# A change to a kernel

A Trainium2 kernel in raw Bass. Each change is traced through the code before it is run; then its result is given, and at the end why.

## The inputs

From the reference program:

~~~python
kernel_name = 'mk_seq_postln_d1_jaxref_r8_4b2c8f'
~~~

The reference program's inputs, by name, type and shape:

~~~text
L0_attn_hidden: float32 [4, 1024, 128]
L0_attn_norm1_w: float32 [128]
L0_attn_norm2_w: float32 [128]
L0_attn_g_wq: float32 [128, 128]
L0_attn_g_kv_down: float32 [128, 32]
L0_attn_g_k_up: float32 [32, 32]
L0_attn_g_v_up: float32 [32, 32]
L0_attn_g_wo: float32 [128, 128]
L0_attn_l_wq: float32 [128, 128]
L0_attn_l_wk: float32 [128, 32]
L0_attn_l_wv: float32 [128, 32]
L0_attn_l_wo: float32 [128, 128]
L0_ffn_sg_w: float32 [256, 128]
L0_ffn_su_w: float32 [256, 128]
L0_ffn_sd_w: float32 [128, 256]
L0_ffn_router_w: float32 [8, 128]
L0_ffn_routing_bias: float32 [8]
L0_ffn_wg: float32 [8, 256, 128]
L0_ffn_wu: float32 [8, 256, 128]
L0_ffn_wd: float32 [8, 128, 256]
~~~

## The kernel

This version passes the check below. Parts that the changes do not touch are left out, as marked.

~~~python
import math
from contextlib import ExitStack
import concourse.bass as bass
from concourse import mybir
F32 = mybir.dt.float32
U32 = mybir.dt.uint32
F16 = mybir.dt.float16
ALU = mybir.AluOpType
ACT = mybir.ActivationFunctionType
AX = mybir.AxisListType
P = 128
D = 128
# ... lines 13 to 19 left out
TILES = B * TPB
WINDOW = 32
CT = 4
CN = CT * P
CHUNKS = TILES // CT
# ... lines 25 to 28 left out
EXPERTS = 8
FF = 256
# ... lines 31 to 37 left out
BANK = 512
def nth(steps, name):
    return steps.index(name) + 1
LAYERS = 2
SLOT_COLS = 2 * BANK
RING_SLOTS = 2
PROB_SLOTS = 6
# ... lines 45 to 62 left out
SHARES = 3
FINAL = SHARES - 1
SHARE_CHUNKS = (4, 2, 2)
SHARE_TILES = tuple(CT * n for n in SHARE_CHUNKS)
TILES_SO_FAR = tuple(sum(SHARE_TILES[:n + 1]) for n in range(SHARES))
SHARE_FIRST = (0,) + TILES_SO_FAR[:-1]
POSITIONS = 2 * TILES + EXPERTS
# ... lines 70 to 137 left out
FILLED = {0: (1, 0), 1: (1, 1), 3: (2, 0)}
FILL_PAIRS = [c * CT // 2 + pair for c in FILLED for pair in range(CT // 2)]
# ... lines 140 to 144 left out
class Steps:
    def __init__(self, engine, steps, semaphore, value):
        self.engine, self.steps, self.semaphore, self.value = engine, steps, semaphore, value
    def __call__(self, name, instruction, *operands):
        before = self.value(nth(self.steps, name) - 1)
        if not isinstance(before, int) or before:
            self.engine.wait_ge(self.semaphore, before)
        instruction(*operands).then_inc(self.semaphore, 1)
def picked(part, name):
    return nth(P_DVE[part], name)
# ... lines 155 to 167 left out
def choose(dve, st, v, part, p_dve, ranked, stage):
    step = Steps(dve, P_DVE[part], p_dve, lambda n: n)
# ... lines 170 to 174 left out
    prob, is_, place, pick1, others, pick2, picks, slot = (
        v[n][:, 0:tiles, :] for n in ("prob", "is_", "place", "pick1", "others", "pick2", "picks", "slot"))
    top1, first, top2, total, slot1, slot2 = (
# ... lines 178 to 180 left out
    index, marked, table, base = st["index"], st["marked"], st["table"], v["base"]
# ... lines 182 to 214 left out
        step("earlier", dve.tensor_copy, slot, ranked[0])
    if stage == "scan":
        for n, shift in enumerate(SHIFTS[part]):
# ... lines 218 to 249 left out
        for n, shift in enumerate(END_SHIFTS[part]):
# ... lines 251 to 263 left out
        step("place", dve.scalar_tensor_tensor, block, block, start[:, 0:1], st["numbers"][:, 0:positions], ALU.add, ALU.add)
# ... lines 265 to 286 left out
    order, step, local = [], FIRST_STEP, iter((1, b, qt) for b in range(B) for qt in range(TPB))
# ... lines 288 to 312 left out
def attention_layers(nc, st):
    x, ident, ident_half, band = (st[k] for k in ("x", "ident", "ident_half", "band"))
# ... lines 315 to 322 left out
    for n, (tile, kt, pair, step) in enumerate(order):
# ... lines 324 to 330 left out
    for when, _, _, tile, _ in weighed_in:
# ... lines 332 to 365 left out
    before = {}
    for q in sorted(range(QTILES), key=first_weighed.get):
        before[q] = next((p for p in sorted(range(QTILES), key=first_weighed.get, reverse=True)
                          if bank_of[p] == bank_of[q] and first_weighed[p] < first_weighed[q]), None)
# ... lines 370 to 378 left out
        return PREPARE_SMALL if chunk in SMALL else PREPARE_FIRST if chunk == (0, 0, CT) else PREPARE_LOCAL if chunk[0] else PREPARE
# ... lines 380 to 384 left out
        for chunk, start in zip(CHUNK_ORDER, starts):
# ... lines 386 to 417 left out
    for chunk, start in zip(CHUNK_ORDER, starts):
# ... lines 419 to 428 left out
    for first, entries in ((starts[-1], FILL), (slot_step[N - LAST_LOCALS], FILL_END)):
# ... lines 430 to 435 left out
    with ExitStack() as ctx:
        def sb(name, shape, dt=F32):
            return ctx.enter_context(nc.sbuf_tensor(name, shape, dt))
        def ps(name, shape, dt=F32):
            return ctx.enter_context(nc.psum_tensor(name, shape, dt))
        def sem(name):
            return ctx.enter_context(nc.semaphore(name))
        def two(name, shape, dt=F32):
# ... lines 444 to 454 left out
        def scores_at(n, at_col, width):
            first = n % RING_SLOTS * SLOT_COLS + at_col
            return ps_s[:, first:first + width]
        def probs_at(n, at_col, width):
            first = n % PROB_SLOTS * SLOT_COLS + at_col
# ... lines 460 to 484 left out
        fill_gates, fill_silus, fill_ups, fill_hiddens, fill_downs, fill_moves, fill_adds = (
            sem(n) for n in ("fill_gates", "fill_silus", "fill_ups", "fill_hiddens", "fill_downs", "fill_moves", "fill_adds"))
        by_head = pairs[:].rearrange("p t s g i d -> p (t s g) i d")
        scored, exped, shut, banded, weighed = (sem(n) for n in ("scored", "exped", "shut", "banded", "weighed"))
        sums_turned, inverses, heads_ready, heads_turned, y_ready, added = (
            sem(n) for n in ("sums_turned", "inverses", "heads_ready", "heads_turned", "y_ready", "added"))
        squared, summed, logged, inverted = (sem(n) for n in ("squared", "summed", "logged", "inverted"))
        xn_ready, xt_turned, xt_ready, projected, rope, roped_ready = (
            sem(n) for n in ("xn_ready", "xt_turned", "xt_ready", "projected", "rope", "roped_ready"))
        head_squared, head_logged, head_inverted, norm, split, paired, turned, parts_out = (
            sem(n) for n in ("head_squared", "head_logged", "head_inverted", "norm", "split", "paired",
                             "turned", "parts_out"))
        values_out, keys_out = (sem(n) for n in ("values_out", "keys_out"))
        rows_cleared = sem("rows_cleared")
        r_loaded, r_dve, r_powered, r_turned, r_moved, r_logits, route_made = (
            sem(n) for n in ("r_loaded", "r_dve", "r_powered", "r_turned", "r_moved", "r_logits",
                             "route_made"))
        p_dve, p_exped, p_ranked = (st[n] for n in ("p_dve", "p_exped", "p_ranked"))
# ... lines 503 to 505 left out
        values_zeroed, blocks_zeroed, values_cleared, band_made, cleared = (
            sem(n) for n in ("values_zeroed", "blocks_zeroed", "values_cleared", "band_made", "cleared"))
# ... lines 508 to 531 left out
        def fill_tokens(n):
            first = FILL_PAIRS[n] * 2 % CT
# ... lines 534 to 569 left out
        def _(sp):
# ... lines 571 to 573 left out
            for name in ("weights", "w_router", "bias", "constants", "ids"):
                source = st["expert_ins"][name]
                sp.dma_start(st[name][:], source if len(source.shape) > 1 else source.partition_broadcast(P)
# ... lines 577 to 608 left out
        def _(pool):
            newest, sent = [], [0] * FINAL
# ... lines 611 to 624 left out
            def scale(chunk, k):
# ... lines 626 to 628 left out
                pool.tensor_tensor(xn[:, 0:n, :], x[:, tiles_of(chunk), :], rstd[:, 0:n].unsqueeze(2).to_broadcast([P, n, D]),
# ... lines 630 to 652 left out
            def spread_keys(chunk, k):
# ... lines 654 to 658 left out
                for part in range(FINAL):
# ... lines 660 to 681 left out
            def repeat_band():
# ... lines 683 to 689 left out
                repeat(band, BANK, half_band[:], 2 * REP, 2 * KEYS)
# ... lines 691 to 704 left out
            def make_route():
                pool.memset(half[:], -0.5).then_inc(route_made, 1)
                pool.memset(st["ones"][:], 1.0).then_inc(route_made, 1)
                pool.memset(st["earlier"][:], 1.0).then_inc(route_made, 1)
# ... lines 709 to 716 left out
                pool.affine_select(out=st["earlier"][:], in_=st["earlier"][:], compare_op=ALU.is_gt, fill=0.0, base=0,
                                   pattern=[[1, P]], channel_multiplier=-1).then_inc(route_made, 1)
                pool.wait_ge(route_made, ROUTE_MADE)
            def route_power(chunk, k):
                pool.wait_ge(r_dve, route_value(k, "var_eps"))
                pool.tensor_tensor(r_rstd[:], r_rstd[:], half[:, 0:CT], ALU.pow).then_inc(r_powered, 1)
                issued(r_powered, k + 1)
            def send(chunk, k, i):
                part = chosen_after[k]
                if i == 0:
                    pool.wait_ge(rows_cleared, 16 * ROWS_CLEARED)
                    pool.wait_ge(route_made, ROUTE_MADE)
                    pool.wait_ge(p_dve[part], picked(part, "index2"))
                    pool.wait_ge(r_dve, route_value(k, TOKEN))
                t, n = SHARE_FIRST[part] + i // 2, i % 2
                pool.indirect_dma_start(
                    st["x_rows"], bass.IndirectOffsetOnAxis(ap=st["index"][:, t, n:n + 1], axis=0), st["marked"][:, t, :], None
# ... lines 734 to 744 left out
            def fill_added(n):
                pool.wait_ge(fill_moves, n + 1)
                if not n:
                    pool.wait_ge(st["dispatched"][0], 16 * 2 * SHARE_TILES[0])
# ... lines 749 to 769 left out
        def _(act):
# ... lines 771 to 783 left out
            def zero(to, semaphore):
                act.activation(to.rearrange("p (n d) -> p n d", d=P), ident[:].unsqueeze(1).to_broadcast([P, to.shape[1] // P, P]),
# ... lines 786 to 801 left out
            def route_move(chunk, k):
                act.wait_ge(r_turned, k + 1)
                if k in FILLED:
                    act.wait_ge(weighed, batch_weighed(0, FILLED[k][0]))
# ... lines 806 to 812 left out
            def fill_gated(n):
# ... lines 814 to 818 left out
                act.activation(fill_gated_to[n % FILL_BUFFERS], of[:, 0:BANK], ACT.Silu).then_inc(fill_silus, 1)
                act.activation(fill_up_to[n % FILL_BUFFERS], of[:, BANK:], ACT.Copy).then_inc(fill_ups, 1)
# ... lines 821 to 829 left out
        def _(dve):
# ... lines 831 to 839 left out
            def sum_squares(chunk, k):
# ... lines 841 to 844 left out
                dve.tensor_scalar(mean[:, of], mean[:, of], 1.0 / D, RMS_EPS, ALU.mult, ALU.add).then_inc(summed, 1)
# ... lines 846 to 914 left out
            def move_parts(chunk, k, j):
# ... lines 916 to 925 left out
                first, width = (c + 2 * j) * P, min(2, size_of(chunk) - 2 * j) * P
                dve.tensor_copy(qs[b % QUERY_BATCHES][:, :, first:first + width], side_parts(chunk, j)[:, :, 0:width]).then_inc(parts_out, 1)
# ... lines 928 to 966 left out
            def route_step(k):
                return Steps(dve, R_STEPS, r_dve, lambda n, k=k: k * len(R_STEPS) + n)
# ... lines 969 to 974 left out
            def route_stats(chunk, k):
                for t in range(CT):
                    route_step(k)(f"stats{t}", dve.bn_stats, r_stats[:, t, :], x[:, tiles_of(chunk).start + t, :])
            def route_moments(chunk, k):
                for t in range(CT):
                    route_step(k)(f"moments{t}", dve.bn_aggr, r_moments[:, t, :], r_stats[:, t, :])
                route_step(k)("var_eps", dve.tensor_scalar, r_rstd[:], r_moments[:, :, 1], LN_EPS, None, ALU.add)
# ... lines 982 to 987 left out
            def route_bias(chunk, k):
# ... lines 989 to 992 left out
                first = k * CT - SHARE_FIRST[part]
                route_step(k)("logit", dve.tensor_tensor, choice["logits"][part][:, first:first + CT, :], side_logits(chunk),
                              st["bias"][:].unsqueeze(1).to_broadcast([P, CT, EXPERTS]), ALU.add)
            def choose_stage(chunk, k, stage):
# ... lines 997 to 1003 left out
                choose(dve, st, choice, part, p_dve[part], ranked, stage)
# ... lines 1005 to 1010 left out
        def _(pe):
            side_free = [None] * SIDES
            open_tiles = []
            def warm(*place):
                products, bank = WARM.get(place, (0, None))
# ... lines 1016 to 1025 left out
            def turn_tokens(chunk, k):
# ... lines 1027 to 1029 left out
                for t in range(size_of(chunk)):
                    last = pe.transpose(side_tokens(chunk)[:, t * P:(t + 1) * P], xn[:, t, :], ident[:])
# ... lines 1032 to 1059 left out
            def route_turn(chunk, k):
# ... lines 1061 to 1063 left out
                for t in range(CT):
                    last = pe.transpose(side_route(chunk)[:, t * P:(t + 1) * P], x[:, tiles_of(chunk).start + t, :], ident[:])
# ... lines 1066 to 1075 left out
            def choose_rank(chunk, k):
# ... lines 1077 to 1079 left out
                picks = choice["picks"][:, 0:SHARE_TILES[part], :]
                pe.wait_ge(p_dve[part], picked(part, "picks"))
                take_side(bank_for[chunk, "choose_rank"], p_dve[part], picked(part, "earlier"))
                pe.matmul(side_ranks(chunk)[:, 0], st["earlier"][:], picks, start=True, stop=True)
                pe.matmul(side_ranks(chunk)[:, 1], st["ones"][:], picks, start=True, stop=True).then_inc(p_ranked[part], 1)
            def score(n):
# ... lines 1086 to 1096 left out
                if layer:
                    blocks = key_blocks(qt)
                    for m, (kb, at_query, width, at_col) in enumerate(blocks):
                        first = qt * P + at_query
                        last = pe.matmul(scores_at(n, at_col, REP * width).rearrange("p (r q) -> p r q", r=REP),
                                         kd[b % 2][:, kb, :], qs[b % QUERY_BATCHES][:, :, first:first + width], start=True,
# ... lines 1103 to 1105 left out
                for j in range(2):
                    g = 2 * pair + j
                    rows = slice(g * KEYS, (g + 1) * KEYS)
                    last = pe.matmul(scores_at(n, j * BANK, BANK).rearrange("p (r q) -> p r q", r=REP),
# ... lines 1110 to 1112 left out
            def weigh(w):
# ... lines 1114 to 1147 left out
                for g in range(GROUPS):
                    last = pe.matmul(bank[g * VW:(g + 1) * VW, :, :], va[b % VALUE_BATCHES][:, kt, g, :],
                                     probs_at(n + g // 2, g % 2 * BANK, BANK).rearrange("p (r q) -> p r q", q=P),
# ... lines 1151 to 1166 left out
            def fill_down(n):
# ... lines 1168 to 1173 left out
                for t in range(2):
                    for f in range(2):
                        at_col = 2 * FF + f * D
                        last = pe.matmul(fill_sums(n)[:, t, :], hidden[:, f, t, :], weights[:, at_col:at_col + D], start=f == 0,
# ... lines 1178 to 1191 left out
PAIRS = POSITIONS // 2
# ... lines 1193 to 1196 left out
SHARED_FIRST = [8, 9, 10, 11]
SHARED_LAST = [j for j in range(TILES // 2) if j not in SHARED_FIRST + FILL_PAIRS]
SEQUENCE = ([("shared", j) for j in SHARED_FIRST] + [("routed", m) for m in range(PAIRS)] + [("shared", j) for j in SHARED_LAST])
ROUTED_AT = {m: n for n, (kind, m) in enumerate(SEQUENCE) if kind == "routed"}
SHARED_AT = {j: n for n, (kind, j) in enumerate(SEQUENCE) if kind == "shared"}
MARKED_AT = {ROUTED_AT[m] + 2: m // GROUP for m in range(0, PAIRS, GROUP)}
LATE_BEGIN = 0
LATE_MOMENTS = 2
LATE_SHIFT = 4
LATE_TOKENS = {5: (0, 2), 6: (2, 5), 7: (5, 8)}
LATE_TURNS = (8, 9)
LOGITS_AT = 10
LATE_EXP_AT = 10
FINAL_SENDS = 9
# ... lines 1211 to 1221 stand in the diff
STEPS = range(0, len(SEQUENCE) + 7)
def expert_phase(nc, ins, out, st):
    x, ident, weights, choice = (st[k] for k in ("x", "ident", "weights", "choice"))
    index, table, x_rows, dispatched = (st[k] for k in ("index", "table", "x_rows", "dispatched"))
    late = slice(LATE * CT, CHUNKS * CT)
# ... lines 1227 to 1232 stand in the diff
    with ExitStack() as ctx:
        def sb(name, shape, dt=F32):
            return ctx.enter_context(nc.sbuf_tensor(name, shape, dt))
        def ps(name, shape, dt=F32):
            return ctx.enter_context(nc.psum_tensor(name, shape, dt))
        def sem(name):
            return ctx.enter_context(nc.semaphore(name))
        x_in = sb("x_in", [P, LATE_TILES, D])
        choice["past"] = sb("past", [P, SHARE_POSITIONS[FINAL] * LISTS[FINAL]])
        tokens_t = sb("tokens_t", [P, TILES, P])
        acc = sb("acc", [P, TILES, D])
# ... lines 1244 to 1248 left out
        y = [sb(f"y{m}", [P, 2, D]) for m in range(PAIRS)]
        to_row, of_weight = sb("to_row", [P, PAIRS, 2], U32), sb("of_weight", [P, PAIRS, 2])
        is_first = sb("is_first", [P, GROUP, 2])
        chosen_y = [sb(f"chosen_y{f}", [P, CT, 2, D]) for f in range(CHUNKS)]
        result = [sb(f"result{p}", [P, CT, D]) for p in range(RESULTS)]
        stats = [sb(f"stats{f}", [P, CT, 6]) for f in range(CHUNKS)]
        moments = [sb(f"moments{f}", [P, CT, 2]) for f in range(CHUNKS)]
        rstd, shift = ([sb(f"{n}{f}", [P, CT]) for f in range(CHUNKS)] for n in ("rstd", "shift"))
        l_stats, l_moments = sb("l_stats", [P, LATE_TILES, 6]), sb("l_moments", [P, LATE_TILES, 2])
        l_rstd, l_shift = (sb(n, [P, LATE_TILES]) for n in ("l_rstd", "l_shift"))
        y_rows = nc.dram_tensor("y_rows", [2 * TILES * P + 2 * EXPERTS * P, D], F32).ap()
        ps_gu = [ps(f"ps_gu{p}", [P, 2, 2 * FF]) for p in range(2)]
# ... lines 1261 to 1267 stand in the diff
        rows_loaded = [sem(f"rows_loaded{p}") for p in range(RING)]
        marks_read = sem("marks_read")
        y_sent = [sem(f"y_sent{half}") for half in range(2)]
        rows_turned, rows_moved, tokens_turned, tokens_moved = (
            sem(n) for n in ("rows_turned", "rows_moved", "tokens_turned", "tokens_moved"))
        gates, silus, hiddens, h_turned, h_moved, downs, y_out = (
# ... lines 1274 to 1279 stand in the diff
        def after(engine, semaphore, value):
            if value > 0:
                engine.wait_ge(semaphore, value)
        def part_of(m):
            return sum(m >= end for end in SHARE_PAIRS)
        def half_of(m):
            return int(m >= EARLY_PAIRS)
        def chunk(c):
            return slice(c * CT, (c + 1) * CT)
        def routed(n):
            return SEQUENCE[n][0] == "routed"
        def routed_before(n):
            return sum(kind == "routed" for kind, _ in SEQUENCE[:max(n, 0)])
        def gate(n):
            return ps_gu[n % 2][:, :, 0:FF] if routed(n) else ps_gu[n % 2][:, 0].rearrange("p (t f) -> p t f", f=FF)
        def up(n):
            return ps_gu[n % 2][:, :, FF:] if routed(n) else ps_gu[n % 2][:, 1].rearrange("p (t f) -> p t f", f=FF)
        def beside(n):
            return n > ROUTED_AT[PAIRS - 1] and n % 2 == 1
        def y_of(n):
# ... lines 1300 to 1305 stand in the diff
        block = ctx.enter_context(nc.Block())
        @block.sync
        def _(sp):
            sp.dma_start(x_in[:], st["hidden_tiles"][:, late, :]).then_inc(x_loaded, 16)
            def load_chosen(half):
                sp.wait_ge(y_sent[half], 16 * 2 * (PAIRS - EARLY_PAIRS if half else EARLY_PAIRS))
                for f in [f for f in GATHERED_AT if (f >= SHARE_CHUNKS[0]) == bool(half)]:
                    of = y_rows[2 * f * CN:2 * (f + 1) * CN, :].rearrange("(t p k) d -> p t k d", p=P, k=2)
                    sp.dma_start(chosen_y[f][:], of).then_inc(chosen[f], 16)
            row_at = [sp.alloc_register(f"row{k}") for k in range(2 * GROUP)]
            for m in range(PAIRS):
                if m % GROUP == 0:
                    after(sp, p_dve[part_of(m)], picked(part_of(m), "row"))
                    sp.load(row_at, st["row_table"][0:1, 2 * m:2 * (m + GROUP)])
                    first_rows = [sp.snap(r, min_val=0, max_val=(X_BLOCKS - 1) * P) for r in row_at]
                if m == 0 or m in SHARE_PAIRS:
                    sp.wait_ge(dispatched[part_of(m)], 16 * 2 * SHARE_TILES[part_of(m)])
# ... lines 1323 to 1330 left out
            for p in range(RESULTS):
                sp.wait_ge(out_stored[p], 16 * CHUNKS // RESULTS)
        @block.gpsimd
        def _(pool):
            def late_power():
                pool.wait_ge(l_dve, nth(LATE_STEPS, "var_eps"))
                pool.tensor_tensor(l_rstd[:], l_rstd[:], st["half"][:], ALU.pow).then_inc(l_powered, 1)
            def dispatch():
                pool.wait_ge(p_dve[FINAL], picked(FINAL, "index2"))
                pool.wait_ge(l_tokens, LATE_TILES)
                for t in range(SHARE_FIRST[FINAL], TILES):
                    for k in range(2):
                        pool.indirect_dma_start(
                            x_rows, bass.IndirectOffsetOnAxis(ap=index[:, t, k:k + 1], axis=0), st["marked"][:, t, :], None
                        ).then_inc(dispatched[FINAL], 16)
            def send_y(m):
                pool.wait_ge(y_out, ROUTED_AT[m] + 1)
                for t in range(2):
                    pool.indirect_dma_start(
# ... lines 1350 to 1356 stand in the diff
                    t, k = SHARE_FIRST[1] + i // 2, i % 2
                    pool.indirect_dma_start(
                        x_rows, bass.IndirectOffsetOnAxis(ap=index[:, t, k:k + 1], axis=0), st["marked"][:, t, :], None
                    ).then_inc(dispatched[1], 16)
            dispatch_rest()
            late_power()
            for m in range(PAIRS):
# ... lines 1364 to 1368 left out
            for f in results:
                if f not in FILLED:
                    power(f)
        @block.scalar
        def _(act):
            def silu(n):
                act.wait_ge(gates, n + 1)
                after(act, hiddens, n - 1)
                act.activation(gated[n % 2][:], gate(n), ACT.Silu).then_inc(silus, 1)
            def move_rows(m):
                act.wait_ge(rows_turned, m + 1)
                after(act, gates, ROUTED_AT[m] - 1)
                act.activation(rows_t[m % 2][:], ps_x[:, 0:2, :], ACT.Copy).then_inc(rows_moved, 1)
            def move_tokens(c):
                act.wait_ge(tokens_turned, TURNED.index(c) + 1)
                act.activation(tokens_t[:, chunk(c), :], ps_x[:], ACT.Copy).then_inc(tokens_moved, 1)
            def move_hidden(n):
                act.wait_ge(h_turned, SEQUENCE[n][1] + 1)
                after(act, downs, n - 1)
                act.activation(hidden_t[n % 2][:], ps_h[:], ACT.Copy).then_inc(h_moved, 1)
            def store_result(f):
                place = results.index(f)
                act.wait_ge(f_result, CT * (place + 1))
                act.dma_start(out.rearrange("b (t p) d -> p (b t) d", p=P)[:, chunk(f), :], result[place % RESULTS][:]
# ... lines 1393 to 1402 stand in the diff
                for t in range(begin, end):
                    of = x[:, LATE * CT + t, :]
                    act.activation(of, of, ACT.Identity, bias=l_shift[:, t:t + 1], scale=l_rstd[:, t:t + 1]).then_inc(l_tokens, 1)
            for c in turned_at(-1):
                move_tokens(c)
            for step in STEPS:
                if step < len(SEQUENCE):
                    silu(step)
                    if step + 1 < len(SEQUENCE) and routed(step + 1):
                        move_rows(SEQUENCE[step + 1][1])
                if 0 <= step - 1 < len(SEQUENCE) and routed(step - 1):
# ... lines 1414 to 1418 left out
                if step == LATE_EXP_AT:
                    act.wait_ge(l_dve, nth(LATE_STEPS, "logit"))
                    act.activation(choice["logits"][FINAL][:], choice["logits"][FINAL][:], ACT.Exp, scale=-1.0).then_inc(p_exped[FINAL], 1)
                for f in [f for f, when in END_AT.items() if when + END_STEPS[f] == step]:
                    normed(f)
                    store_result(f)
        @block.vector
        def _(dve):
# ... lines 1427 to 1437 stand in the diff
                dve.wait_ge(silus, n + 1)
                if routed(n):
                    after(dve, h_turned, routed_before(n - 1))
                    to = hidden[n % 2][:]
                else:
                    after(dve, downs, n - 1)
                    to = hidden_t[n % 2][:].rearrange("p f t n -> p f (t n)")
                dve.tensor_tensor(to, up(n), gated[n % 2][:], ALU.mult).then_inc(hiddens, 1)
            def move_y(n):
                dve.wait_ge(downs, n + 1)
                kind, m = SEQUENCE[n]
                if kind == "routed":
                    dve.wait_ge(marks_read, len(MARKS) * (m // GROUP + 1))
                    dve.tensor_tensor(y[m][:], y_of(n), of_weight[:, m, :].unsqueeze(2).to_broadcast([P, 2, D]), ALU.mult
                                      ).then_inc(y_out, 1)
                    return
                c = m * 2 // CT
                if c in IN_TIME:
                    dve.wait_ge(f_dve[c], nth(END, "second"))
                base = acc if c in IN_TIME else x
                pair = slice(2 * m, 2 * m + 2)
                dve.tensor_tensor(acc[:, pair, :], base[:, pair, :], y_of(n), ALU.add).then_inc(y_out, 1)
                if c in IN_TIME:
                    dve.wait_ge(y_out, n + 1)
                    end_pair(c, m % 2)
            def read_marks(g):
                pairs = slice(g * GROUP, (g + 1) * GROUP)
                step = Steps(dve, MARKS, marks_read, lambda n: g * len(MARKS) + n)
                for m in range(g * GROUP, (g + 1) * GROUP):
                    dve.wait_ge(rows_loaded[m % RING], 32 * (m // RING + 1))
                if g * GROUP in SHARE_PAIRS:
                    part = part_of(g * GROUP)
                    dve.wait_ge(p_dve[part], picked(part, "weights_at"))
                of = rows[:, g * GROUP % RING:g * GROUP % RING + GROUP, :, :]
                step("is_first", dve.tensor_tensor, is_first[:], of[:, :, :, FIRST_EXPERT],
                     choice["expert"][:, 2 * g * GROUP:2 * (g + 1) * GROUP].rearrange("p (m t) -> p m t", t=2), ALU.is_equal)
                step("to_row", dve.scalar_tensor_tensor, to_row[:, pairs, :], is_first[:], -1.0, of[:, :, :, TO_ROW], ALU.mult,
                     ALU.add)
                step("gain", dve.tensor_tensor, is_first[:], is_first[:], of[:, :, :, GAIN_AT], ALU.mult)
                step("weight", dve.tensor_tensor, of_weight[:, pairs, :], is_first[:], of[:, :, :, WEIGHT], ALU.add)
# ... lines 1478 to 1485 stand in the diff
            for n in STEPS:
                if n < len(SEQUENCE):
                    multiply(n)
                if n in MARKED_AT:
                    read_marks(MARKED_AT[n])
                if 0 <= n - LAST < len(SEQUENCE):
                    move_y(n - LAST)
                if n == LATE_BEGIN:
                    dve.wait_ge(x_loaded, 16)
                    late_step()("sum", dve.tensor_tensor, x[:, late, :], x[:, late, :], x_in[:], ALU.add)
                    for t in range(LATE_TILES):
                        late_step()(f"stats{t}", dve.bn_stats, l_stats[:, t, :], x[:, LATE * CT + t, :])
                if n == LATE_MOMENTS:
                    for t in range(LATE_TILES):
                        late_step()(f"moments{t}", dve.bn_aggr, l_moments[:, t, :], l_stats[:, t, :])
                    late_step()("var_eps", dve.tensor_scalar, l_rstd[:], l_moments[:, :, 1], LN_EPS, None, ALU.add)
                if n == LATE_SHIFT:
                    dve.wait_ge(l_powered, 1)
                    late_step()("shift", dve.scalar_tensor_tensor, l_shift[:], l_moments[:, :, 0], -1.0, l_rstd[:], ALU.mult, ALU.mult)
                if n == LOGITS_AT:
                    dve.wait_ge(l_logits, 1)
                    late_step()("logit", dve.tensor_tensor, choice["logits"][FINAL][:], ps_r[:, 0],
                                st["bias"][:].unsqueeze(1).to_broadcast([P, LATE_TILES, EXPERTS]), ALU.add)
                for part, stage in [(part, stage) for part, at in PICK_AT.items() for stage, when in at.items() if when == n]:
                    if stage == "prob":
                        dve.wait_ge(p_exped[part], 1)
# ... lines 1512 to 1520 stand in the diff
                    end_step(f)("var_eps", dve.tensor_scalar, rstd[f][:], moments[f][:, :, 1], LN_EPS, None, ALU.add)
                for f in [f for f, when in END_AT.items() if when + END_STEPS[f] - 1 == n]:
                    dve.wait_ge(f_rstd, powers.index(f) + 1)
                    end_step(f)("shift", dve.scalar_tensor_tensor, shift[f][:], moments[f][:, :, 0], -1.0, rstd[f][:], ALU.mult,
                                ALU.mult)
        @block.tensor
        def _(pe):
# ... lines 1528 to 1532 left out
            def load_weights(m):
                if m in SHARE_PAIRS:
                    pe.wait_ge(p_dve[part_of(m)], picked(part_of(m), "table"))
# ... lines 1536 to 1539 left out
            def gate_up(n):
                kind, m = SEQUENCE[n]
                if kind == "routed":
                    pe.wait_ge(rows_moved, m + 1)
                else:
                    pe.wait_ge(tokens_moved, TURNED.index(2 * m // CT) + 1)
                after(pe, hiddens, n - 1)
                if kind == "routed":
                    for t, e in enumerate(weights_at[m]):
                        last = pe.matmul(ps_gu[n % 2][:, t, :], rows_t[m % 2][:, t, :], weights[:, bass.ds(e, 2 * FF)],
                                         start=True, stop=True)
                else:
                    for f in range(2 * FF // P):
                        last = pe.matmul(ps_gu[n % 2][:, f // 2, f % 2 * 2 * P:(f % 2 + 1) * 2 * P],
                                         weights[:, f * P:(f + 1) * P], tokens_t[:, 2 * m:2 * m + 2, :], start=True, stop=True)
                last.then_inc(gates, 1)
            def turn_hidden(n):
                pe.wait_ge(hiddens, n + 1)
                after(pe, h_moved, SEQUENCE[n][1])
                for t in range(2):
                    for f in range(2):
                        last = pe.transpose(ps_h[:, f, t, :], hidden[n % 2][:, t, f * P:(f + 1) * P], ident[:])
                last.then_inc(h_turned, 1)
            def turn_rows(m):
                pe.wait_ge(rows_loaded[m % RING], 32 * (m // RING + 1))
                side_free()
                side_moved["rows"] = (rows_moved, m + 1)
                for t in range(2):
                    last = pe.transpose(ps_x[:, t, :], rows[:, m % RING, t, 0:D], ident[:])
                last.then_inc(rows_turned, 1)
            def turn_tokens(c):
                side_free()
                side_moved["tokens"] = (tokens_moved, TURNED.index(c) + 1)
                for t in range(CT):
                    last = pe.transpose(ps_x[:, t, :], x[:, c * CT + t, :], ident[:])
                last.then_inc(tokens_turned, 1)
            def down(n):
                kind, m = SEQUENCE[n]
                if kind == "routed":
                    pe.wait_ge(h_moved, m + 1)
                else:
                    pe.wait_ge(hiddens, n + 1)
                after(pe, y_out, y_before(n) + 1)
                if beside(n):
                    pe.wait_ge(h_moved, PAIRS)
                y_to = y_of(n)
                for t in range(2):
                    for f in range(2):
                        at_col = 2 * FF + f * D
                        of = weights[:, bass.ds(weights_at[m][t] + at_col, D)] if kind == "routed" else \
# ... lines 1590 to 1595 stand in the diff
                if n < len(SEQUENCE):
                    gate_up(n)
                    if n + 1 < len(SEQUENCE) and routed(n + 1):
                        turn_rows(SEQUENCE[n + 1][1])
                if 0 <= n - 1 < len(SEQUENCE) and routed(n - 1):
                    turn_hidden(n - 1)
                if 0 <= n - LAST < len(SEQUENCE):
                    down(n - LAST)
                for part in [part for part, at in PICK_AT.items() if at.get("weights", -2) + 1 == n]:
                    pe.wait_ge(p_dve[part], picked(part, "picks"))
                    picks = choice["picks"][:, 0:SHARE_TILES[part], :]
                    pe.matmul(ps_r[:, 1], st["earlier"][:], picks, start=True, stop=True)
                    pe.matmul(ps_r[:, 2], st["ones"][:], picks, start=True, stop=True).then_inc(p_ranked[part], 1)
                if n == LOGITS_AT:
                    pe.wait_ge(tokens_moved, TURNED.index(CHUNKS - 1) + 1)
                    for t in range(LATE_TILES):
                        last = pe.matmul(ps_r[:, 0, t, :], tokens_t[:, LATE * CT + t, :], st["w_router"][:], start=True,
                                         stop=True)
                    last.then_inc(l_logits, 1)
                for c in turned_at(n):
                    if c >= LATE:
                        pe.wait_ge(l_tokens, CT * (c - LATE + 1))
# ... lines 1618 to 1623 stand in the diff
        up = ctx.enter_context(nc.sbuf_tensor("up", [32, 2 * KV], F32))
        ps_w = ctx.enter_context(nc.psum_tensor("ps_w", [P, 2 * KV], F32))
        latent_loaded, made, folded = (ctx.enter_context(nc.semaphore(n)) for n in ("latent_loaded", "made", "folded"))
        block = ctx.enter_context(nc.Block())
        first = [
            (st["norm_w"][0][:], ins["norm1_w"].rearrange("(p a) -> p a", a=1)),
            (st["wall"][0][:, 0:D], ins["g_wq"]),
# ... lines 1631 to 1634 left out
        second = [
# ... lines 1636 to 1642 left out
        def _(sp):
# ... lines 1644 to 1647 left out
            for to, of in second:
                sp.dma_start(to, of).then_inc(st["local_loaded"], 16)
        @block.scalar
        def _(act):
            for to, of in first:
                act.dma_start(to, of).then_inc(st["global_loaded"], 16)
        @block.gpsimd
        def _(pool):
            for m in ("ident", "ident_half", "zeros"):
# ... lines 1657 to 1660 left out
            for m, value in (("ident", 1.0), ("ident_half", 1.0)):
# ... lines 1662 to 1669 left out
        def _(dve):
            dve.wait_ge(folded, 1)
            dve.tensor_copy(st["wall"][0][:, D:PROJ], ps_w[:]).then_inc(folded, 1)
            dve.wait_ge(folded, 2)
def program(nc, ins, out):
    with ExitStack() as ctx:
        def sb(name, shape, dt=F32):
            return ctx.enter_context(nc.sbuf_tensor(name, shape, dt))
        st = {
            "marked": sb("marked", [P, TILES, ROW]),
            "ident": sb("ident", [P, P]), "ident_half": sb("ident_half", [P, P], F16),
# ... lines 1681 to 1684 left out
            "wo": [sb(f"wo{n}", [P, D]) for n in range(2)],
# ... lines 1686 to 1689 left out
        st.update(
            weights=sb("weights", [P, (1 + EXPERTS) * WEIGHTS]),
            constants=sb("constants", [P, CONSTANTS]),
            **{n: [ctx.enter_context(nc.semaphore(f"{n}{part}")) for part in range(SHARES)] for n in ("p_dve", "p_exped", "p_ranked")},
            expert_ins=ins, global_loaded=ctx.enter_context(nc.semaphore("global_loaded")),
            x_second=ctx.enter_context(nc.semaphore("x_second")), local_loaded=ctx.enter_context(nc.semaphore("local_loaded")), x_loaded=[ctx.enter_context(nc.semaphore(f"x_in_batch{b}")) for b in range(B)],
            choice=choice_tiles(sb), half=sb("half", [P, SHARE_TILES[FINAL]]),
            x=st["marked"][:, :, 0:D], ids=sb("ids", [P, TILES]), index=sb("index", [P, TILES, 2], U32),
            table=sb("table", [P, POSITIONS], U32), row_table=sb("row_table", [P, POSITIONS], U32), earlier=sb("earlier", [P, P]), ones=sb("ones", [P, P]),
            dispatched=[ctx.enter_context(nc.semaphore(f"dispatched{part}")) for part in range(SHARES)],
            x_rows=nc.dram_tensor("x_rows", [X_BLOCKS * P, ROW], F32).ap(),
            w_router=sb("w_router", [P, EXPERTS]), bias=sb("bias", [P, EXPERTS]),
# ... lines 1702 to 1705 left out
        for name, size in names.items():
# ... lines 1707 to 1726 left out
def kernel(**inputs):
# ... lines 1728 to 1730 left out
    a = {k.replace("L0_attn_", "").replace("L0_ffn_", ""): np.asarray(v) for k, v in inputs.items()}
    cos_g, sin_g = rotary(1000000.0)
    cos_l, sin_l = rotary(10000.0)
    def by_turn(wq):
        return wq.reshape(D, GROUPS, REP, HD).transpose(0, 2, 1, 3).reshape(D, HEADS * HD)
    def slices(shared, routed):
        return np.concatenate([shared[None], routed]).transpose(2, 0, 1)
    down = np.concatenate([a["sd_w"][None], a["wd"]]).reshape(1 + EXPERTS, D, FF // P, P).transpose(3, 0, 2, 1)
# ... lines 1739 to 1745 left out
    arrays = {
# ... lines 1747 to 1751 left out
        "weights": np.concatenate([slices(a["sg_w"], a["wg"]), slices(a["su_w"], a["wu"]),
                                   down.reshape(P, 1 + EXPERTS, -1)], axis=2).reshape(D, -1),
        "constants": constants,
        "w_router": a["router_w"].T, "bias": a["routing_bias"],
        "ids": rows[1:B * S * 2:2].reshape(TILES, P).T, "blank": blank,
    }
    arrays = {f"in_{k}": np.ascontiguousarray(v) for k, v in arrays.items()}
    nc = bacc.Bacc("TRN2", target_bir_lowering=False, num_devices=1)
    ins = {k[3:]: nc.dram_tensor(k, v.shape, mybir.dt.from_np(v.dtype), kind="ExternalInput").ap()
           for k, v in arrays.items()}
    out = nc.dram_tensor("out", (B, S, D), F32, kind="ExternalOutput").ap()
    program(nc, ins, out)
    return run_bass_kernel_spmd(nc, [arrays], core_ids=[0]).results[0]["out"]
~~~

## The check

Each version is built for the chip and then run in the instruction-level simulator with its race detector on. The run must end, and the outputs must be finite and agree with the reference within bounds. A version can fail by a data race, a semaphore race, a deadlock, NaN or inf, wrong values, a read of memory that it has not written, or a refusal by the build. The simulator fills memory that was never written with NaN and refuses most reads of bytes that still belong to an earlier tile. The race detector takes semaphore waits and drains, with what follows from them, as order. Queue order serves between TensorE's matmuls and transposes, except in the row-tile case below; on another engine it does not order a compute instruction's write after an earlier compute instruction's read, whatever the distance. It also counts as data races, when nothing orders them, two engines on one PSUM bank and 32-partition quadrant, reads included; two matmuls from different row tiles of one tiling mode into one bank and quadrant; and two Pool instructions in which different Q7 cores both read or both write the same 16 partitions, the cores being counted from each operand's start partition. A wait on an engine's compute instruction covers its earlier compute instructions. Most reads of SBUF or PSUM bytes last written under another tensor's name are refused, padding included.

## Change 1, to the kernel above

~~~diff
--- before.py
+++ after.py
@@ -1211,11 +1211,12 @@
 PICK_AT = {1: {'blocks': 5, 'ends': 7, 'starts': 7, 'past': 7, 'rows': 8, 'experts': 8}, 2: {'prob': 10, 'first': 10, 'second': 11, 'third': 11, 'weights': 11, 'totals': 12, 'scan': 12, 'slots': 12, 'slot1': 13, 'slot2': 13, 'blocks': 14, 'ends': 14, 'starts': 16, 'past': 19, 'rows': 20, 'experts': 20}}
 TURN_AT = {c: SHARED_AT[c * CT // 2] - 3 if c * CT // 2 in SHARED_LAST else SHARED_FIRST.index(c * CT // 2) // 2 - 1
            for c in range(LATE) if c not in FILLED} | {c: LATE_TURNS[c - LATE] for c in range(LATE, CHUNKS)}
-GATHERED_AT = {0: 34, 1: 36, 3: 38, 2: 40, 6: 45, 4: 46, 7: 47, 5: 49}
+GATHERED_AT = {0: 34, 1: 36, 3: 38, 2: 40, 6: 46, 4: 47, 7: 48, 5: 49}
 LAST = 2
 IN_TIME = [f for f, when in GATHERED_AT.items() if f not in FILLED and when <= SHARED_AT[2 * f] + LAST]
 END_AT = {f: SHARED_AT[2 * f + 1] + LAST if f in IN_TIME else when + 1 for f, when in GATHERED_AT.items()}
 END_STEPS = {f: 6 if f in FILLED else 2 for f in END_AT}
+BY_PRODUCT = [f for f in GATHERED_AT if f not in FILLED and f not in IN_TIME]
 POWER_BEFORE = {END_AT[f] - SHARED_AT[SHARED_FIRST[-1]] - LAST: f for f in FILLED}
 FINALS_AFTER = PAIRS - 1
 RESULTS = 4
@@ -1227,6 +1228,7 @@
     MARKS = ["is_first", "to_row", "gain", "weight"]
     END = (["first", "second"] + [f"{name}{t}" for pair in range(CT // 2) for name in ("stats", "moments")
                                   for t in range(2 * pair, 2 * pair + 2)] + ["var_eps", "shift"])
+    END_OF = [[name for name in END if f not in BY_PRODUCT or name not in ("first", "second")] for f in range(CHUNKS)]
     LATE_TILES = (CHUNKS - LATE) * CT
     LATE_STEPS = (["sum"] + [f"stats{t}" for t in range(LATE_TILES)] + [f"moments{t}" for t in range(LATE_TILES)]
                   + ["var_eps", "shift", "logit"])
@@ -1261,7 +1263,8 @@
         ps_h = ps("ps_h", [P, 2, 2, P])
         ps_y = ps("ps_y", [P, 2, D])
         ps_x = ps("ps_x", [P, CT, P])
-        ps_r = ps("ps_r", [P, 3, SHARE_TILES[FINAL], EXPERTS])
+        ps_r_bank = ps("ps_r", [P, BANK])
+        ps_r = ps_r_bank[:, 0:3 * SHARE_TILES[FINAL] * EXPERTS].rearrange("p (k t e) -> p k t e", k=3, e=EXPERTS)
         x_loaded, l_dve, l_powered, l_tokens, l_logits = (
             sem(n) for n in ("x_loaded", "l_dve", "l_powered", "l_tokens", "l_logits"))
         p_dve, p_exped, p_ranked = (st[n] for n in ("p_dve", "p_exped", "p_ranked"))
@@ -1274,6 +1277,7 @@
             sem(n) for n in ("gates", "silus", "hiddens", "h_turned", "h_moved", "downs", "y_out"))
         chosen = [sem(f"chosen{f}") for f in range(CHUNKS)]
         f_dve = [sem(f"f_dve{f}") for f in range(CHUNKS)]
+        f_summed = [sem(f"f_summed{f}") for f in range(CHUNKS)]
         f_rstd, f_result, out_stored = sem("f_rstd"), sem("f_result"), [sem(f"out_stored{p}") for p in range(RESULTS)]
         results = sorted(END_AT, key=END_AT.get)
         powers = results
@@ -1300,6 +1304,11 @@
             return ps_h[:].rearrange("p f t n -> p (f t n)")[:, 0:2 * D].rearrange("p (t d) -> p t d", d=D) if beside(n) else ps_y[:]
         def y_before(n):
             return max([k for k in range(n) if beside(k) == beside(n)], default=-1)
+        def summed_in(f):
+            of = [ps_x[:], ps_r_bank[:], ps_gu[0][:, 0, :], ps_gu[0][:, 1, :]][BY_PRODUCT.index(f)]
+            return of if len(of.shape) == 3 else of[:, 0:CN].rearrange("p (t d) -> p t d", d=D)
+        def final(f, t):
+            return summed_in(f)[:, t, :] if f in BY_PRODUCT else acc[:, f * CT + t, :]
         def turned_at(step):
             return [c for c, when in TURN_AT.items() if when == step]
         TURNED = sorted(TURN_AT, key=TURN_AT.get)
@@ -1350,7 +1359,7 @@
                         y_rows, bass.IndirectOffsetOnAxis(ap=to_row[:, m, t:t + 1], axis=0), y[m][:, t, :], None
                     ).then_inc(y_sent[half_of(m)], 16)
             def power(f):
-                pool.wait_ge(f_dve[f], nth(END, "var_eps"))
+                pool.wait_ge(f_dve[f], nth(END_OF[f], "var_eps"))
                 pool.tensor_tensor(rstd[f][:], rstd[f][:], st["half"][:, 0:CT], ALU.pow).then_inc(f_rstd, 1)
             def dispatch_rest():
                 for i in range(SENT_INSIDE, 2 * SHARE_TILES[1]):
@@ -1393,10 +1402,10 @@
                               ).then_inc(out_stored[place % RESULTS], 16)
             def normed(f):
                 place = results.index(f)
-                act.wait_ge(f_dve[f], nth(END, "shift"))
+                act.wait_ge(f_dve[f], nth(END_OF[f], "shift"))
                 after(act, out_stored[place % RESULTS], 16 * (place // RESULTS))
                 for t in range(CT):
-                    act.activation(result[place % RESULTS][:, t, :], acc[:, f * CT + t, :], ACT.Identity, bias=shift[f][:, t:t + 1],
+                    act.activation(result[place % RESULTS][:, t, :], final(f, t), ACT.Identity, bias=shift[f][:, t:t + 1],
                                    scale=rstd[f][:, t:t + 1]).then_inc(f_result, 1)
             def late_tokens(begin, end):
                 act.wait_ge(l_dve, nth(LATE_STEPS, "shift"))
@@ -1427,11 +1436,11 @@
             def late_step():
                 return Steps(dve, LATE_STEPS, l_dve, lambda n: n)
             def end_step(f):
-                return Steps(dve, END, f_dve[f], lambda n: n)
+                return Steps(dve, END_OF[f], f_dve[f], lambda n: n)
             def end_pair(f, pair):
                 step = end_step(f)
                 for t in range(2 * pair, 2 * pair + 2):
-                    step(f"stats{t}", dve.bn_stats, stats[f][:, t, :], acc[:, f * CT + t, :])
+                    step(f"stats{t}", dve.bn_stats, stats[f][:, t, :], final(f, t))
                 for t in range(2 * pair, 2 * pair + 2):
                     step(f"moments{t}", dve.bn_aggr, moments[f][:, t, :], stats[f][:, t, :])
             def multiply(n):
@@ -1478,8 +1487,6 @@
             def combine(f, n):
                 step = end_step(f)
                 dve.wait_ge(chosen[f], 16)
-                if f not in IN_TIME and f not in FILLED:
-                    dve.wait_ge(y_out, SHARED_AT[2 * f + 1] + 1)
                 step("first", dve.tensor_tensor, acc[:, chunk(f), :], (x if f in IN_TIME or f in FILLED else acc)[:, chunk(f), :],
                      chosen_y[f][:, :, 0, :], ALU.add)
                 step("second", dve.tensor_tensor, acc[:, chunk(f), :], acc[:, chunk(f), :], chosen_y[f][:, :, 1, :], ALU.add)
@@ -1512,9 +1519,11 @@
                     if stage == "totals":
                         dve.wait_ge(p_ranked[part], 1)
                     choose(dve, st, choice, part, p_dve[part], [ps_r[:, 1 + k] for k in range(2)], stage)
-                for f in [f for f, when in GATHERED_AT.items() if when == n]:
+                for f in [f for f, when in GATHERED_AT.items() if when == n and f not in BY_PRODUCT]:
                     combine(f, n)
                 for f in [f for f, when in END_AT.items() if when == n]:
+                    if f in BY_PRODUCT:
+                        dve.wait_ge(f_summed[f], 1)
                     if f not in IN_TIME:
                         for pair in range(CT // 2):
                             end_pair(f, pair)
@@ -1590,6 +1599,16 @@
                             weights[:, at_col:at_col + D]
                         last = pe.matmul(y_to[:, t, :], hidden_t[n % 2][:, f, t, :], of, start=f == 0, stop=f == 1)
                 last.then_inc(downs, 1)
+            def open_sum(f):
+                pe.wait_ge(y_out, SHARED_AT[2 * f + 1] + 1)
+                pe.wait_ge(rows_moved, PAIRS)
+                pe.wait_ge(p_dve[FINAL], picked(FINAL, "earlier"))
+                pe.wait_ge(hiddens, len(SEQUENCE))
+                pe.matmul(summed_in(f), ident[:], acc[:, chunk(f), :], start=True, stop=False)
+            def close_sum(f):
+                pe.wait_ge(chosen[f], 16)
+                pe.matmul(summed_in(f), ident[:], chosen_y[f][:, :, 0, :], start=False, stop=False)
+                pe.matmul(summed_in(f), ident[:], chosen_y[f][:, :, 1, :], start=False, stop=True).then_inc(f_summed[f], 1)
             for c in turned_at(-1):
                 turn_tokens(c)
             for n in STEPS:
@@ -1618,6 +1637,10 @@
                     turn_tokens(c)
                 if n + 2 < len(SEQUENCE) and routed(n + 2) and SEQUENCE[n + 2][1] % GROUP == 0:
                     load_weights(SEQUENCE[n + 2][1])
+            for f in BY_PRODUCT:
+                open_sum(f)
+            for f in BY_PRODUCT:
+                close_sum(f)
 def setup_phase(nc, ins, st):
     with ExitStack() as ctx:
         down_t = ctx.enter_context(nc.sbuf_tensor("down_t", [32, D], F32))
~~~

### Trace

1. The hunks, in order.
 - Constants: GATHERED_AT for chunks 6, 4, 7 goes from 45, 46, 47 to 46, 47, 48. BY_PRODUCT is new.
 - END_OF[f]: the END list, without "first" and "second" for BY_PRODUCT.
 - `ps_r` becomes a view of 192 columns of `ps_r_bank`, [P, 512].
 - `f_summed`: eight new semaphores.
 - `summed_in(f)` picks `ps_x`, `ps_r_bank` or one half of `ps_gu[0]`. `final(f, t)` picks PSUM or `acc`.
 - Pool `power`, ACT `normed`, and DVE `end_step`/`end_pair` take END_OF or `final`.
 - `combine` loses its `y_out` wait. The DVE loop skips it for BY_PRODUCT and waits on `f_summed`.
 - PE gains `open_sum` and `close_sum`, after its step loop.

2. Schedule numbers. CHUNKS is 8, TILES 32, POSITIONS 72 and PAIRS 36. FILL_PAIRS is 0, 1, 2, 3, 6, 7, so SHARED_LAST is 4, 5, 12, 13, 14, 15. SEQUENCE has 4+36+6 = 46 entries: ROUTED_AT[35] = 39, pairs 8..11 at 0..3, pairs 4, 5 at 40, 41, and pairs 12..15 at 42..45. IN_TIME: chunk 2 has 40 <= 42, yes; 6 has 46 <= 44, no; 7 has 48 <= 46, no; 4 and 5, no. BY_PRODUCT = [6, 4, 7, 5], so exactly four entries index the list of four in `summed_in`.

3. END_AT is 0:35, 1:37, 3:39, 2:43, 6:47, 4:48, 7:49, 5:50. `results` sorts to 0, 1, 3, 2, 6, 4, 7, 5. ACT's last `normed` is chunk 5 at 52, and STEPS runs to 52. Does any f drop off the end? No, 52 is included. SP gathers half 1 in dict order 6, 4, 7, 5, which is unchanged.

4. PSUM space. `ps_gu` takes 2 x 4 KiB, four banks; `ps_h`, `ps_y`, `ps_x` and `ps_r_bank` take one each, eight banks or 16 KiB in all. If a tensor takes whole banks, `ps_r` already had its bank. Could 1 KiB `ps_y` be packed unpadded, so that `ps_x` straddles banks? Then `turn_rows` on PE would write the bank that `move_y` on DVE reads, with only side waits between them. The base passed the detector's bank rule, which points to whole banks. The allocator itself is not printed, so this stays an inference.

5. The `ps_r` view: 3·8·8 = 192 columns rearranged with k=3, e=8 gives [P, 3, 8, 8], the old shape. `ps_r[:, 0]`, `ps_r[:, 0, t, :]` and `ps_r[:, 1 + k]` keep their meaning.

6. Operand legality of `pe.matmul(summed_in(f), ident[:], acc[:, chunk(f), :], start=True, stop=False)`. The output is [P, 4, 128], 512 fp32, one bank. The stationary operand is 128x128 fp32, the moving one 128x512 fp32. The Trainium skill's TensorE page allows 512 moving columns and its PSUM page one bank of output. `ps_x[:]` is already 3-D; the other three are 2-D with 512 columns, so `of[:, 0:CN].rearrange` yields [P, 4, 128]. `chosen_y[f][:, :, 0, :]` steps 256 within a partition, with matching shape. The identity gives `ident.T @ rhs = rhs`.

7. Accumulation groups. Four groups are open together: is one cleared by another's start? They lie in four different banks, and start clears only its own bank, so each group keeps its bits. The order per bank is start=True, then False, then False with stop. The result is acc + chosen0 + chosen1, the same sum that `combine` formed.

8. Is `acc` complete when PE reads it? `open_sum` waits `y_out >= SHARED_AT[2f+1]+1`: 44 for 6, 2 for 4, 46 for 7, 4 for 5. `move_y` issues one `y_out` increment per n in order on DVE: pairs 12, 13 are n = 42, 43; pairs 14, 15 are n = 44, 45; pairs 8..11 are n = 0..3. Each chunk has both pairs written. Nothing writes those chunks later, as `combine` is skipped for them.

9. Is `ps_x` free? Its readers are ACT `move_rows` and `move_tokens`. TURN_AT puts chunks 4, 5, 6, 7, 2 at -1, 0, 8, 9, 37. The last `turn_rows(35)` is issued at n = 38, behind `side_free()`. `pe.wait_ge(rows_moved, PAIRS)` is 36, reached only by `move_rows(35)`. The body of `side_free` is left out. The move of chunk 2 must precede row 35's transpose there, as the move reads `ps_x` and the transpose writes it; besides, PE has waited `tokens_moved` for chunk 2 in `gate_up(40)`, since TURNED.index(2)+1 = 5 counts all token moves. All reads of `ps_x` are covered.

10. Is `ps_r` free? DVE reads it for "logit" at step 10 and for ranks at step 12. Could some hidden step after "earlier" read `ranked[1]`? `hiddens >= 46` is met only after DVE's `multiply(45)` at step 45, while PICK_AT for part 2 ends at step 20. Every such read is earlier on DVE, so the wait covers it.

11. Is `ps_gu[0]` free? The last even n is 44. ACT reads `gate(44)` before `silus` 45; DVE waits for it and reads `up(44)` in `multiply(44)`. `hiddens >= 46` covers both. `beside(n)` results use `ps_h`, not `ps_gu`.

12. Deadlock. PE's tail follows all `down` calls; `down(45)` is issued at n = 47. DVE at step 47 runs `move_y(45)` before `dve.wait_ge(f_summed[6], 1)`, because `move_y` stands earlier in the body. So `open_sum(7)`, which needs `y_out` 46, is satisfied without the later wait. Then `close_sum(6)` needs `chosen[6]`: SP waits `y_sent[1]`, Pool sends up to pair 35 need `y_out` 40 and marks. MARKED_AT covers the last group soon after its routed pair, long before 47. Pool's `power` calls for unfilled chunks come after its send loop. Does moving sums 6, 4, 7, 5 into a PE tail invert anything with ACT? ACT's `normed(2)` at 45 needs DVE's "shift" at step 44, with no PE tail involved. ACT's part for 45 is not held by `f_summed`. No cycle appears.

13. Steps counts. For f in BY_PRODUCT, END_OF has 2 fewer names: 4 stats, 4 moments, var_eps = 9, shift = 10. `end_step`, `power` and `normed` all use END_OF[f]. The one remaining `nth(END, "second")` is in `move_y` for IN_TIME chunk 2, whose END_OF equals END. "stats0" now has before = 0 and no wait, but `f_summed` stands directly in front.

14. Readers of the sums. DVE `bn_stats` reads [P, 128] fp32 of PSUM as the only tensor input, which is legal. ACT `activation` reads PSUM and writes SBUF `result`. ACT waits for "shift" = 10, whose chain of Steps waits follows all stats, so DVE and ACT never read one bank together. PE may still close 7 or 5 while DVE reads 6; the banks differ. Are chunks 7 and 5, both in `ps_gu[0]`, safe? Columns 0..511 and 512..1023 are separate 2 KiB banks, and the base already writes 512-column matmuls there.

15. The removed waits. `combine`'s `chosen[f]` wait moves to `close_sum`, and its `y_out` wait to `open_sum`. Remaining `combine` calls are for 0, 1, 3, 2, which never took that branch. `f_summed[f]` has one increment and one waiter. `f_rstd` order is unchanged: Pool powers 2, 6, 4, 7, 5, DVE waits index+1.

16. Unwritten memory through the identity: the check would fail if any element read were unwritten. `acc` chunks are whole (step 8), and `chosen_y[f]` is loaded whole from rows that the base also summed. Nothing new is read.

17. Weighing. The riskiest new access is the start matmul into reused banks while DVE or ACT might still read them. `pe.wait_ge(hiddens, len(SEQUENCE))` and `pe.wait_ge(rows_moved, PAIRS)` close it for `ps_gu[0]`, `ps_r_bank` and `ps_x`. What remains is the unseen PSUM allocator. The forecast is a pass.

Verdict before the run: it passes the check (chance of passing: 88 in 100).

### Result

The version passed the check. It also gave the right result on a Trainium2 chip.

## Why change 1 passed

A near version deadlocked:

~~~text
DeadlockException: Deadlock detected!
simulate(): machine quiescent with 21 timeline(s) still parked — deadlock:
  core 0 I-11968: parked on SemWait { wait: SyncWait { sync_type: semaphore, id: 200, ant_name: Some("y_out"), wait_mode: sem_ge_imm, wait_value: Some(46), wait_reg: None }, receive_overhead_ns: 12 }
  core 0 I-8173: parked on SemWait { wait: SyncWait { sync_type: semaphore, id: 227, ant_name: Some("out_stored0"), wait_mode: sem_ge_imm, wait_value: Some(32), wait_reg: None }, receive_overhead_ns: 0 }
[cut]
~~~

From that version to this one:

~~~diff
--- before.py
+++ after.py
@@ -1212,5 +1212,5 @@
 TURN_AT = {c: SHARED_AT[c * CT // 2] - 3 if c * CT // 2 in SHARED_LAST else SHARED_FIRST.index(c * CT // 2) // 2 - 1
            for c in range(LATE) if c not in FILLED} | {c: LATE_TURNS[c - LATE] for c in range(LATE, CHUNKS)}
-GATHERED_AT = {0: 34, 1: 36, 3: 38, 2: 40, 6: 45, 4: 46, 7: 47, 5: 48}
+GATHERED_AT = {0: 34, 1: 36, 3: 38, 2: 40, 6: 46, 4: 47, 7: 48, 5: 49}
 LAST = 2
 IN_TIME = [f for f, when in GATHERED_AT.items() if f not in FILLED and when <= SHARED_AT[2 * f] + LAST]
~~~

The easiest place to break is the meeting of the PE tail with the DVE step loop. PE runs `open_sum` for all of 6, 4, 7, 5 before any `close_sum`. `open_sum(7)` waits `y_out` at `SHARED_AT[15] + 1` = 46, which only `move_y(45)` at DVE step 47 supplies.

DVE waits `f_summed[6]` at `END_AT[6]`, which is `GATHERED_AT[6] + 1`. With 6 at 46, that is step 47, where `move_y(n - LAST)` stands earlier in the body, so the increment is issued before the wait.

In the near version 6 stood at 45, so DVE waited at step 46. PE needed `y_out` 46 before it could close sum 6, and DVE needed that sum before it could reach step 47. The message shows a wait on `y_out` for 46, most likely PE's in `open_sum(7)`. The wait on `out_stored0` for 32 is likely SP's final wait, a consequence. The listing is cut, so DVE's park on `f_summed` is inferred.

The deciding rule comes from the code: each engine meets its waits in program order, and an increment placed behind a wait cannot release it. Bank reuse is closed separately by the `rows_moved`, `p_dve[FINAL]` and `hiddens` waits in `open_sum`.

The trace in hindsight. Step 12 decided it: `move_y(45)` precedes `dve.wait_ge(f_summed[6], 1)` within step 47. The near version confirms that this order has no step to spare.

Recounted: SEQUENCE has 46 entries, `END_AT` for 6, 4, 7, 5 is 47, 48, 49, 50, the `y_out` waits are 44, 2, 46, 4, `TURNED.index(2) + 1` is 5, and "shift" is 10. 

Step 4 rested on an inference about the unprinted allocator; the pass settles that it builds and that no bank conflict was found. Step 9 rested partly on the omitted body of `side_free`, but the `gate_up(40)` wait closes it on printed lines. Step 12's remark on `MARKED_AT` used a `GROUP` that is not printed; the completed run settles it.

To carry over. When one engine opens several sums before closing the first, take the largest semaphore value that any of the opens needs. Check that the supplying engine issues that increment before its own first wait on a closed sum.
